# A change to a kernel

A Trainium2 kernel in raw Bass. Each change is traced through the code before it is run; then its result is given, and at the end why.

## The inputs

From the reference program:

~~~python
kernel_name = 'mk_vit_tower_cls_d1_tok_img1024_r4_459782'
~~~

The reference program's inputs, by name, type and shape:

~~~text
x: float32 [16, 96, 96, 3]
cls_tok: float32 [1, 1, 256]
L0_tok_W_proj: float32 [256, 768]
L0_tok_b_proj: float32 [256]
L0_tok_pos_emb: float32 [36, 256]
L0_attn_W_qkv: float32 [256, 768]
L0_attn_b_qkv: float32 [768]
L0_attn_W_out: float32 [256, 256]
L0_attn_b_out: float32 [256]
L0_ffn_w_red: float32 [256, 16]
L0_ffn_wg: float32 [8, 16]
L0_ffn_w1: float32 [8, 256, 1024]
L0_ffn_b1: float32 [8, 1024]
L0_ffn_w2: float32 [8, 1024, 256]
L0_ffn_b2: float32 [8, 256]
~~~

## The kernel

This version passes the check below. Parts that the changes do not touch are left out, as marked.

~~~python
from contextlib import ExitStack
import numpy as np
import concourse.bass as bass
from concourse import mybir
ALU = mybir.AluOpType
ACT = mybir.ActivationFunctionType
F32 = mybir.dt.float32
BF16 = mybir.dt.bfloat16
U32 = mybir.dt.uint32
I32 = mybir.dt.int32
AX = mybir.AxisListType
B, PATCHES, D, HEADS, DH = 16, 36, 256, 16, 16
S = PATCHES + 1
T = B * S
P = 128
NT = -(-T // P)
TP = NT * P
# ... lines 18 to 23 left out
PAIRS = B // 2
ROW_B = 64
ROWS = ROW_B + S
# ... lines 27 to 29 left out
GH = 3
CH = -(-HEADS // GH)
GS = GH * S
VW = DH + 1
VI = HEADS * VW
HALF = T // 2
HALF_T = -(-HALF // P)
E, F = 8, 1024
FT = F // P
OVF = (T + E * (P - 1)) // P - E
RING = 4
FIRST = D + 2 * P
EPS = 1e-5
WARM = 4
# ... lines 44 to 50 stand in the diff
_at = 0
for _name, _n in (("ident", P), ("kmask", HQ), ("vmask", 2 * HEADS), ("revidx", E), ("revval", NT * E),
                  ("thr", OVF), ("tri", E * E), ("tilenum", OVF), ("tilerow", OVF), ("pow", 2), ("tok", NT), ("norow", 1),
                  ("patch", NT)):
    _F[_name] = (_at, _at + _n)
    _at += _n
NF = _at
_B = {}
_at = 0
for _name, _n in (("seat", ROW_B), ("causal", HS), ("ones", P), ("before", P), ("base", NT * E)):
    _B[_name] = (_at, _at + _n)
    _at += _n
NB = _at
PROJ_AT = {-(-min(P * (j + 1), T) // (2 * S)) - 1 + 3: j for j in range(NT)}
STEPS = max(PROJ_AT) + 1
LAST = PAIRS - 1
SPLIT = ((0, 32), (32, S))
VALUES_AT = (0, 1, 2, 2, 6)
DV = D + E
def constants():
# ... lines 71 to 78 left out
    put("revidx", E - np.arange(E)[None])
    tok = p[:, None] + P * np.arange(NT)[None]
    put("revval", ((tok < T)[:, :, None] * (E - np.arange(E))[None, None]).reshape(P, -1))
# ... lines 82 to 101 left out
    iota = (APART * (1 + slot // P) + slot % P).astype(np.float32).reshape(1, ONCHIP * P)
    return cf, cb.astype(np.dtype("bfloat16")), iota
def vit_tower(nc, embed_in, places_in, b_proj, w_qkv, b_qk, b_v, w_out, w_out_t, b_out, b_out_c, wg, w_red_t, w1, b1, w2, b2,
              cf_d, cb_d, iota_d, out):
    ctx = ExitStack()
    with ctx:
# ... lines 108 to 116 left out
        def C(name):
            a, b = _F[name]
            return cf[:, a:b]
# ... lines 120 to 122 left out
        ident = C("ident")
        iota = sb("iota", [P, ONCHIP * P])
# ... lines 125 to 148 left out
        bo = sb("bo", [P, E])
        std = sb("std", [P, NT])
# ... lines 151 to 158 left out
        place32 = wide[:, 0:NT * ONCHIP * P].rearrange("p (j s) -> p j s", j=NT)
# ... lines 160 to 167 left out
        veps = sb("veps", [P, NT])
        rstd = sb("rstd", [P, NT])
        stats2 = sb("stats2", [P, NT, 6])
        mv2 = sb("mv2", [P, NT, 2])
        veps2 = sb("veps2", [P, NT])
        rstd2 = sb("rstd2", [P, NT])
        shift2 = sb("shift2", [P, NT])
        hz = sb("hz", [P, NT, ROW])
        nil = sb("nil", [P, ROW])
        xn = hz[:, :, D:2 * D]
        hG = h[:, :, D:D + E]
        blank = nil[:, 0:D].bitcast(BF16)
        hz_id = hz[:, :, :].bitcast(U32)[:, :, 2 * D]
        hz_score = hz[:, :, 2 * D + 1]
        lg = sb("lg", [P, NT, E])
        lmax = sb("lmax", [P, NT])
        prio = sb("prio", [P, NT, E])
        best = sb("best", [P, NT])
        hotb = sb("hotb", [P, NT, E], BF16)
        low = sb("low", [P, NT, E])
        elow = sb("elow", [P, NT, E])
        esum = sb("esum", [P, NT])
        rtmp = sb("rtmp", [P, NT, E])
        key = sb("key", [P, NT])
# ... lines 192 to 210 left out
        more = wide[:, NT * ONCHIP * P:NT * ONCHIP * P + (E - RING) * ROW].rearrange("p (r n) -> p r n", r=E - RING)
        gt = late(2 * FT * P).rearrange("p (b f n) -> p b f n", b=2, f=FT)
        xt = late(2 * KD * P).rearrange("p (b k n) -> p b k n", b=2, k=KD)
        yout = pos[:, 0:2, :]
        hsum = sb("hsum", [P, 2, D])
        def row_of(t):
            r = t % E
            return rows[:, r, :] if r < RING else more[:, r - RING, :]
        w1s = sb("w1s", [P, RING, KD, F])
        w2s = sb("w2s", [P, RING, FT, D])
        vrow = hz[:, :, 0:D]
        v3 = [w[0:GS, RING - 1, :, :].rearrange("p a b -> p (a b)").rearrange("p (b d) -> p b d", d=D)
              for w in (w1s, w2s)]
        ps = ctx.enter_context(nc.psum_tensor("ps", [P, 8, 512], F32))
# ... lines 225 to 231 stand in the diff
        bo_ps = ps[:, 6, 40:40 + E]
        xg = hz[:, :, D:DV]
        def o_bank(u):
            return BO if u < LAST - 1 else LAST - u
        names = """loaded_rest loaded_pos loaded_bproj loaded_iota pos_ready loaded_cf loaded_cb loaded_wqkv loaded_wout loaded_bqk
            loaded_bv loaded_bout loaded_b1 loaded_b2 loaded_wg loaded_wred
            embedded h_saved veps_ready rstd_ready xn_ready xnt_ps xnt_ready vrow_ps vrow_ready vrow_stored
# ... lines 239 to 246 stand in the diff
            meta_ready
            dve_chain""".split()
        q = {n: sem(n) for n in names}
        loaded_emb = [sem(f"loaded_emb{k}") for k in range(KE)]
        loaded_v = [sem(f"loaded_v{g}") for g in range(2)]
        loaded_w = [sem(f"loaded_w{r}") for r in range(RING)]
        scattered = [sem(f"scattered{b}") for b in range(2)]
        gathered = [sem(f"gathered{t}") for t in range(E)]
        block = ctx.enter_context(nc.Block())
        def tile_of(t):
            b1t = b1s[:, t, :] if t < E else b1o[:, t - E, :]
            b2t = b2s[:, t, :] if t < E else b2o[:, t - E, :]
            return t % RING, b1t, b2t
        @block.sync
        def _(sp):
# ... lines 262 to 269 left out
            sp.dma_start(woutt[:, :, :], w_out_t.rearrange("(k p) n -> p k n", p=P)).then_inc(q["loaded_woutt"], 16)
# ... lines 271 to 278 left out
            sp.dma_start(of_expert[0:P, :, :], nil[:, :].unsqueeze(1).to_broadcast([P, E, ROW]))\
              .then_inc(q["slots_cleared"], 16)
            for g, (j0, j1) in enumerate(((0, HALF_T), (HALF_T, NT))):
                sp.wait_ge(q["vrow_ready"], j1)
                sp.dma_start(v_d[j0 * P:j1 * P, :].rearrange("(j p) d -> p j d", p=P), vrow[:, j0:j1, :])\
# ... lines 284 to 289 left out
            sp.dma_start(iota[:, :], iota_d.partition_broadcast(P).rearrange("p o n -> p (o n)"))\
              .then_inc(q["loaded_iota"], 16)
# ... lines 292 to 296 left out
            sp.wait_ge(q["v_ready"], PAIRS)
# ... lines 298 to 307 left out
            with sp.If(n > 0):
                for t in range(E):
                    sp.wait_ge(gathered[t], 16)
                for i in range(OVF):
                    sp.dma_start(of_expert[(i + 1) * P:(i + 2) * P, :, :], nil[:, :].unsqueeze(1).to_broadcast([P, E, ROW]))\
# ... lines 313 to 333 left out
        def _(act):
# ... lines 335 to 338 left out
            act.dma_start(bqk[:, :], b_qk).then_inc(q["loaded_bqk"], 16)
            act.dma_start(bv[:, :], b_v).then_inc(q["loaded_bv"], 16)
            act.dma_start(boutc[:, :], b_out_c).then_inc(q["loaded_boutc"], 16)
            def save_turned(j):
                act.wait_ge(q["xnt_ps"], j + 1)
                nc.scalar.activation(xnt[:, :, j * P:(j + 1) * P],
                                     ps[:, 5 + 2 * (j % 2), 0:KD * P].rearrange("p (k n) -> p k n", k=KD),
                                     ACT.Copy).then_inc(q["xnt_ready"], 1)
            def save_values(j):
                act.wait_ge(q["vrow_ps"], j + 1)
                nc.scalar.activation(hz[:, j, 0:DV], ps[:, VALUES_AT[j], 0:DV], ACT.Copy).then_inc(q["vrow_ready"], 1)
            def second_rows(j):
                act.wait_ge(q["veps2_ready"], j + 1)
                nc.scalar.activation(hz[:, j, 0:D], ps[:, PROJ_BANK[j], 0:D], ACT.Copy)
# ... lines 353 to 358 stand in the diff
                    m = nc.scalar.activation(kbd[:, 1, a * B // 2:(a + 1) * B // 2, hd, :],
                                             ps[:, QK_BANK[a][1], 0:HALF].rearrange("p (b s) -> p b s", s=S),
                                             ACT.Identity, bias=bkm[:, hd:hd + 1], scale=C("kmask")[:, hd:hd + 1])
                m.then_inc(q["k1_ready"], 1)
            def second_queries(a):
                act.wait_ge(q["qk_ps"], 4 * a + 4)
                nc.scalar.activation(qt[:, 1, a * HALF:(a + 1) * HALF], ps[:, QK_BANK[a][3], 0:HALF],
                                     ACT.Identity, bias=bqs[:, 1:2], scale=DH ** -0.5).then_inc(q["q1_ready"], 1)
            def exponentials(u):
                act.wait_ge(q["shifted_ready"], u + 1)
                nc.scalar.activation(probs[:, u % 2, 0:ALLS], probs[:, u % 2, 0:ALLS], ACT.Exp).then_inc(q["probs_ready"], 1)
            save_turned(0)
            save_turned(1)
            save_values(0)
# ... lines 373 to 386 left out
            def save_output(u):
                act.wait_ge(q["ot_ps"], u + 1)
                for c in range(KD):
                    src = ps[:, o_bank(u), VI + c * ROWS:VI + c * ROWS + 2 * ROW_B].rearrange("p (a s) -> p a s", a=2)[:, :, 0:S]
                    nc.scalar.activation(ot[:, c, u * 2 * S:(u + 1) * 2 * S].rearrange("p (a s) -> p a s", a=2),
                                         src, ACT.Identity, bias=bv[:, c:c + 1]).then_inc(q["ot_ready"], 1)
            def save_probs(u):
                if u >= 2:
                    act.wait_ge(q["o_ps"], u - 1)
                for half in range(2):
                    act.wait_ge(q["probst_ps"], 2 * u + half + 1)
                    nc.scalar.activation(probst[:, u % 2, half * GH * ROWS:(half + 1) * GH * ROWS],
                                         ps[0:GS, BP + half, 0:GH * ROWS], ACT.Copy).then_inc(q["probst_ready"], 1)
            def weigh(j):
                act.wait_ge(q["rstd2_ready"], j + 1)
                nc.scalar.activation(elow[:, j, :], low[:, j, :], ACT.Exp, scale=rstd2[:, j:j + 1],
                                     accum_out=esum[:, j:j + 1]).then_inc(q["esum_ready"], 1)
            for i in range(1, PAIRS):
                if i >= 3:
                    save_output(i - 3)
                save_probs(i - 1)
# ... lines 408 to 428 stand in the diff
                b1t = tile_of(t)[1]
                if t >= 2:
                    act.wait_ge(q["y_ps"], t - 1)
                for f in range(FT):
                    if f % 4 == 0:
                        act.wait_ge(q["hidden_ps"], 2 * t + f // 4 + 1)
                    nc.scalar.activation(gt[:, t % 2, f, :],
                                         ps[:, 2 * (t % 2) + f // 4, (f % 4) * P:(f % 4 + 1) * P],
                                         ACT.Gelu, bias=b1t[:, f:f + 1]).then_inc(q["gelu_ready"], 1)
            for t in range(E):
                gelu(t)
            act.wait_ge(q["meta_ready"], 1)
            n = act.value_load(meta[0:1, 2 * OVF:2 * OVF + 1], min_val=0, max_val=OVF)
# ... lines 442 to 446 left out
        def _(pe):
# ... lines 448 to 451 left out
            for _ in range(WARM):
                nc.tensor.matmul(ps[:, BZ, :], blank[:, 0:P], blank, start=True, stop=True)
            for k in range(KE - 3):
# ... lines 455 to 459 left out
                if k == 1:
                    pe.wait_ge(q["wgn_ready"], 1)
                    nc.tensor.transpose(ps[0:16, BZ, 0:E], wgn[:, :], ident[0:E, 0:E]).then_inc(q["wgnt_ps"], 1)
                if k == KE - 4:
                    pe.wait_ge(q["wgnt_ready"], 1)
                    pe.wait_ge(q["wred_ready"], 1)
                    for c in range(KD):
                        m = nc.tensor.matmul(ps[:, BZ, 16 + c * E:16 + (c + 1) * E], wredt[:, c * P:(c + 1) * P],
# ... lines 468 to 471 left out
            for j in range(NT):
# ... lines 473 to 475 left out
                if j == NT - 2:
                    pe.wait_ge(q["gc_ready"], 1)
                    pe.wait_ge(q["loaded_woutt"], 16)
                    for c in range(KD):
                        for k in range(KD):
                            nc.tensor.matmul(wg_ps[:, c, :], woutt[:, k, c * P:(c + 1) * P], Gc[:, k, :],
                                             start=(k == 0), stop=(k == KD - 1))
                    pe.wait_ge(q["loaded_boutc"], 16)
                    for k in range(KD):
                        m = nc.tensor.matmul(bo_ps, boutc[:, k:k + 1].to_broadcast([P, P]), Gc[:, k, :],
                                             start=(k == 0), stop=(k == KD - 1))
                    m.then_inc(q["wg_ps"], 1)
# ... lines 488 to 494 left out
            def value_rows(j):
# ... lines 496 to 498 left out
                elif j == HALF_T:
                    pe.wait_ge(q["vrow_ready"], HALF_T)
                else:
                    pe.wait_ge(q["wg_ready"], 1)
                for k in range(KD):
                    m = nc.tensor.matmul(ps[:, VALUES_AT[j], 0:DV], xnt[:, k, j * P:(j + 1) * P],
# ... lines 505 to 512 left out
            def scores(u):
# ... lines 514 to 517 left out
                if u == PAIRS // 2:
# ... lines 519 to 548 left out
            pe.wait_ge(q["vrow_ready"], HALF_T - 1)
# ... lines 550 to 559 left out
            pe.wait_ge(q["vrow_ready"], NT)
            keys_or_queries(1, 1)
            def transposed(u):
                pe.wait_ge(q["probs_ready"], u + 1)
                for half in range(2):
                    if u >= 1:
                        pe.wait_ge(q["probst_ready"], 2 * (u - 1) + half + 1)
                    for g in range(GH):
                        at = (half * GH + g) * GS
                        m = nc.tensor.transpose(ps[0:GS, BP + half, g * ROWS:(g + 1) * ROWS],
                                                probs[:, u % 2, at:at + GS], ident[0:ROWS, 0:ROWS])
                    m.then_inc(q["probst_ps"], 1)
            def attend(u):
                pe.wait_ge(q["v_ready"], u + 1)
                if u == 0:
                    pe.wait_ge(q["k1_ready"], 2)
                elif u < LAST - 1:
                    pe.wait_ge(q["ot_ready"], KD * u)
                for g in range(CH):
                    if g % GH == 0:
                        pe.wait_ge(q["probst_ready"], 2 * u + g // GH + 1)
                    n = min(GH, HEADS - g * GH) * VW
                    for a, w in ((0, ROW_B), (1, S)):
                        col = (2 * u + a) * VI + g * GH * VW
                        at = g * ROWS + a * ROW_B
                        m = nc.tensor.matmul(ps[a * ROW_B:a * ROW_B + w, o_bank(u), g * GH * VW:g * GH * VW + n],
                                             probst[:, u % 2, at:at + w], vbd[:, col:col + n], start=True, stop=True)
                m.then_inc(q["o_ps"], 1)
            def turned(u):
                pe.wait_ge(q["o_ready"], u + 1)
                for c in range(KD):
                    m = nc.tensor.transpose(ps[:, o_bank(u), VI + c * ROWS:VI + (c + 1) * ROWS],
                                            o[:, u % 2, c * P:(c + 1) * P], ident[0:ROWS, 0:ROWS])
                m.then_inc(q["ot_ps"], 1)
            def project(j):
                for k in range(KD):
                    m = nc.tensor.matmul(ps[:, PROJ_BANK[j], 0:DV], ot[:, k, j * P:(j + 1) * P], wout[:, k, :],
                                         start=(k == 0 and j < BY_PE), stop=(k == KD - 1))
# ... lines 598 to 609 stand in the diff
                                     hotb[:, i, :].unsqueeze(1).to_broadcast([P, j1 - a, E]), start=False, stop=False)
                nc.tensor.matmul(part, CB("before"), hotb[:, j0:j1, :].rearrange("p j e -> p (j e)"),
                                 start=False, stop=True).then_inc(q["cum_ps"], 1)
            def dispatch(j):
                if j < BY_PE:
# ... lines 615 to 626 stand in the diff
                if i >= 3:
                    turned(i - 3)
                transposed(i - 1)
                if i == 1:
                    pe.wait_ge(q["k0_ready"], 2)
                    keys_or_queries(1, 2)
                if i >= 2:
                    attend(i - 2)
                if i == 2:
                    pe.wait_ge(q["q0_ready"], 2)
                    keys_or_queries(1, 3)
                if i in PROJ_AT:
                    j = PROJ_AT[i]
                    if j == 0:
# ... lines 641 to 676 stand in the diff
                    pe.wait_ge(q["xt_ready"], t - ONCHIP - 1)
                for k in range(KD):
                    m = nc.tensor.transpose(ps[:, 6 + t % 2, k * P:(k + 1) * P],
                                            row_of(t)[:, D + k * P:D + (k + 1) * P], ident)
                m.then_inc(q["xt_ps"], 1)
            def hidden(t):
                r = t % RING
                pe.wait_ge(loaded_w[r], 32 * (t // RING + 1) + (32 if t >= E else 0))
                if t == 0:
                    pe.wait_ge(q["count_ready"], 1)
                if t < ONCHIP:
                    pe.wait_ge(q["soon0_ready"], t + 1)
                    pe.wait_ge(q["soon1_ready"], t + 1)
                else:
# ... lines 691 to 730 left out
        def _(dve):
            chain = [0]
            def link(ins):
                chain[0] += 1
                ins.then_inc(q["dve_chain"], 1)
                dve.wait_ge(q["dve_chain"], chain[0])
# ... lines 737 to 740 left out
            link(V.tensor_tensor(wgsq[:, :], wgs[:, :], wgs[:, :], ALU.mult))
            V.tensor_reduce(wgv[:, 0:1], wgsq[:, :], AX.X, ALU.add).then_inc(q["wg_sq"], 1)
            dve.wait_ge(q["wg_norm"], 1)
            link(V.tensor_scalar(wgv[:, 2:3], wgv[:, 1:2], 1e-4, None, ALU.max))
            link(V.reciprocal(wgv[:, 3:4], wgv[:, 2:3]))
            V.tensor_scalar(wgn[:, :], wgs[:, :], wgv[:, 3:4], None, ALU.mult).then_inc(q["wgn_ready"], 1)
            def norm_stats(src, st, m, ve, j, signal):
                link(V.bn_stats(st[:, j, :], src))
                link(V.bn_aggr(m[:, j, :], st[:, j, :]))
                V.tensor_scalar(ve[:, j:j + 1], m[:, j, 1:2], EPS, None, ALU.add).then_inc(signal, 1)
            def norm_apply(dst, src, m, rs, j):
                return V.tensor_scalar(dst, src, m[:, j, 0:1], rs[:, j:j + 1], ALU.subtract, ALU.mult)
            V.memset(nil[:, 2 * D + 1:ROW], 0.0).then_inc(q["nil_ready"], 1)
            V.tensor_copy(nil[:, :].bitcast(U32)[:, 2 * D:2 * D + 1], C("norow")).then_inc(q["nil_ready"], 1)
            V.tensor_copy(hz_id, C("tok")).then_inc(q["ids_ready"], 1)
            dve.wait_ge(q["loaded_wred"], 16)
            link(V.tensor_reduce(wmean[:, 0:1], wredt[:, :], AX.X, ALU.add))
            link(V.tensor_scalar(wmean[:, 1:2], wmean[:, 0:1], -1.0 / D, None, ALU.mult))
            V.tensor_scalar(wredt[:, :], wredt[:, :], wmean[:, 1:2], None, ALU.add).then_inc(q["wred_ready"], 1)
            dve.wait_ge(q["wgnt_ps"], 1)
            V.tensor_copy(wgnt[:, :], ps[0:16, BZ, 0:E]).then_inc(q["wgnt_ready"], 1)
            dve.wait_ge(q["g_ps"], 1)
            V.tensor_copy(Gc, ps[:, BZ, 16:16 + KD * E].rearrange("p (k e) -> p k e", e=E)).then_inc(q["gc_ready"], 1)
            dve.wait_ge(q["loaded_bqk"], 16)
            V.tensor_scalar(bkm[:, :], C("kmask"), bqk[:, KD + 1:KD + 2], None, ALU.mult)
            V.tensor_scalar(bqs[:, :], bqk[:, 0:KD], DH ** -0.5, None, ALU.mult).then_inc(q["bqs_ready"], 1)
            dve.wait_ge(q["loaded_bproj"], 16)
            dve.wait_ge(q["loaded_pos"], 16)
            for j in range(NT):
                V.scalar_tensor_tensor(pos[:, j, :], bproj[:, :], C("patch")[:, j:j + 1], pos[:, j, :],
                                       ALU.mult, ALU.add).then_inc(q["pos_ready"], 1)
            for j in range(NT + 1):
                if j < NT:
                    dve.wait_ge(q["embedded"], j + 1)
                    dve.wait_ge(q["pos_ready"], j + 1)
                    V.tensor_tensor(h[:, j, 0:D], ps[:, j, 0:D], pos[:, j, :], ALU.add).then_inc(q["h_saved"], 1)
                    dve.wait_ge(q["h_saved"], j + 1)
                    norm_stats(h[:, j, 0:D], stats, mv, veps, j, q["veps_ready"])
                if j:
                    dve.wait_ge(q["rstd_ready"], j)
                    norm_apply(xn[:, j - 1, :], h[:, j - 1, 0:D], mv, rstd, j - 1).then_inc(q["xn_ready"], 1)
            def first_keys(a):
                dve.wait_ge(q["qk_ps"], 4 * a + 1)
                for hd in range(HQ):
                    m = V.tensor_scalar(kbd[:, 0, a * B // 2:(a + 1) * B // 2, hd, :],
                                        ps[:, QK_BANK[a][0], 0:HALF].rearrange("p (b s) -> p b s", s=S),
                                        bqk[:, KD:KD + 1], C("kmask")[:, hd:hd + 1], ALU.add, ALU.mult)
                m.then_inc(q["k0_ready"], 1)
            def first_queries(a):
                dve.wait_ge(q["qk_ps"], 4 * a + 3)
                V.tensor_scalar(qt[:, 0, a * HALF:(a + 1) * HALF], ps[:, QK_BANK[a][2], 0:HALF],
                                DH ** -0.5, bqs[:, 0:1], ALU.mult, ALU.add).then_inc(q["q0_ready"], 1)
            def softmax_top(u):
                s3 = ps[0:ROWS, 2 * (u % 2):2 * (u % 2) + 2, 0:2 * QS].rearrange("p r (h s) -> p r h s", s=S)
                dve.wait_ge(q["scores_ps"], u + 1)
                link(V.tensor_reduce(negmax[:, u % 2, :].rearrange("p (r h) -> p r h", r=2), s3, AX.X, ALU.max, negate=True))
                if u >= 2:
                    dve.wait_ge(q["probst_ps"], 2 * (u - 1))
                V.tensor_tensor(probs[:, u % 2, 0:ALLS].rearrange("p (r h s) -> p r h s", r=2, s=S), s3,
                                negmax[:, u % 2, :].rearrange("p (r h) -> p r h", r=2).unsqueeze(3)
                                .to_broadcast([ROWS, 2, HH, S]), ALU.add).then_inc(q["shifted_ready"], 1)
            def own_logits(j):
# ... lines 803 to 826 stand in the diff
                                            low[:, of, :].rearrange("p j e -> p (j e)"), 0.0,
                                            C("revval")[:, j0 * E:j1 * E], ALU.is_equal, ALU.mult))
# ... lines 829 to 844 stand in the diff
            def weighted(u):
                o3 = ps[0:ROWS, o_bank(u), 0:VI].rearrange("p (h w) -> p h w", w=VW)
                dve.wait_ge(q["o_ps"], u + 1)
                link(V.reciprocal(rsum[:, u % 2, :], o3[:, :, DH:VW].rearrange("p h w -> p (h w)")))
                if u >= 2:
                    dve.wait_ge(q["ot_ps"], u - 1)
                V.tensor_tensor(o[:, u % 2, :].rearrange("p (h w) -> p h w", w=DH), o3[:, :, 0:DH],
                                rsum[:, u % 2, :].unsqueeze(2).to_broadcast([ROWS, HEADS, DH]), ALU.mult)\
                    .then_inc(q["o_ready"], 1)
            dve.wait_ge(q["wg_ps"], 1)
            V.tensor_copy(WG, wg_ps)
            V.tensor_copy(bo[:, :], bo_ps).then_inc(q["wg_ready"], 1)
            dve.wait_ge(q["bqs_ready"], 1)
            first_keys(0)
            first_queries(0)
            softmax_top(0)
            first_keys(1)
            for i in range(1, PAIRS):
# ... lines 863 to 904 stand in the diff
                                     C("thr").unsqueeze(1).to_broadcast([P, E, OVF]), ALU.is_gt))
                link(V.tensor_reduce(novf[:, :], over[:, :, :], AX.X, ALU.add))
                link(V.tensor_tensor(pre[:, :, :], C("tri").rearrange("p (a b) -> p a b", b=E),
                                     novf[:, :].unsqueeze(1).to_broadcast([P, E, E]), ALU.mult))
                link(V.tensor_reduce(incl[:, :], pre[:, :, :], AX.X, ALU.add))
                link(V.tensor_tensor(tcmp[:, :, :], incl[:, :].unsqueeze(1).to_broadcast([P, OVF, E]),
                                     C("tilenum").unsqueeze(2).to_broadcast([P, OVF, E]), ALU.is_le))
                link(V.tensor_reduce(teid[:, :], tcmp[:, :, :], AX.X, ALU.add))
                V.tensor_scalar(meta[:, 0:OVF], teid[:, :], float(E - 1), None, ALU.min)
                V.tensor_copy(meta[:, 2 * OVF:2 * OVF + 1], incl[:, E - 1:E])
                link(V.tensor_tensor(obefore[:, :, :], tcmp[:, :, :], novf[:, :].unsqueeze(1).to_broadcast([P, OVF, E]), ALU.mult))
                link(V.tensor_reduce(obase[:, :], obefore[:, :, :], AX.X, ALU.add))
                link(V.scalar_tensor_tensor(orow[:, :], teid[:, :], float(APART), C("tilerow"), ALU.mult, ALU.add))
                link(V.scalar_tensor_tensor(orow[:, :], obase[:, :], -float(P), orow[:, :], ALU.mult, ALU.add))
# ... lines 919 to 926 left out
            def result(t):
# ... lines 928 to 930 left out
                V.scalar_tensor_tensor(hsum[:, t % 2, :], b2t, score, row_of(t)[:, 0:D],
                                       ALU.mult, ALU.add).then_inc(q["hsum_ready"], 1)
# ... lines 933 to 936 left out
                V.scalar_tensor_tensor(yout[:, t % 2, :], ps[:, 4 + t % 2, 0:D], score,
                                       hsum[:, t % 2, :], ALU.mult, ALU.add).then_inc(q["y_ready"], 1)
# ... lines 939 to 956 left out
        def _(pool):
            pool.memset(qt[:, :, T:TP], 0.0)
            pool.memset(hz[:, :, 2 * D + 2:ROW], 0.0)
# ... lines 960 to 964 left out
            pool.tensor_tensor(wgv[:, 1:2], wgv[:, 0:1], C("pow")[0:E, 1:2], ALU.pow).then_inc(q["wg_norm"], 1)
            for j in range(NT):
                pool.wait_ge(q["veps_ready"], j + 1)
                pool.tensor_tensor(rstd[:, j:j + 1], veps[:, j:j + 1], C("pow")[:, 0:1], ALU.pow)\
# ... lines 969 to 971 left out
            pool.tensor_copy(
                vbd[:, :].rearrange("p (a h w) -> p a h w", a=PAIRS, w=VW)[:, :, :, DH],
                C("vmask")[0:GS, :].unsqueeze(1).to_broadcast([GS, PAIRS, 2 * HEADS])).then_inc(q["v_zeroed"], 1)
            pool.wait_ge(q["loaded_bout"], 16)
            for j in range(NT):
                pool.wait_ge(q["xn_ready"], j + 1)
                pool.tensor_tensor(h[:, j, 0:D], h[:, j, 0:D], bout[:, :], ALU.add).then_inc(q["hb_ready"], 1)
            pool.wait_ge(q["v_zeroed"], 2)
            for u in range(PAIRS):
                g = u // (PAIRS // 2)
                b0 = 2 * u - g * PAIRS
                pool.wait_ge(loaded_v[g], 16 * GH * len(SPLIT))
                pool.tensor_tensor(
# ... lines 985 to 1002 stand in the diff
                                        bounds_check=(E + 1) * APART - 1, oob_is_err=False).then_inc(q["spread"], 16)
            def scatter(t):
                pool.wait_ge(q["y_ready"], t + 1)
                pool.indirect_dma_start(out, bass.IndirectOffsetOnAxis(row_of(t).bitcast(U32)[:, 2 * D:2 * D + 1], 0), yout[:, t % 2, :], None,
                                        bounds_check=T - 1, oob_is_err=False).then_inc(scattered[t % 2], 16)
            pool.wait_ge(q["ids_ready"], 1)
# ... lines 1009 to 1015 stand in the diff
            for t in range(E):
                scatter(t)
            pool.wait_ge(q["meta_ready"], 1)
            n = pool.value_load(meta[0:1, 2 * OVF:2 * OVF + 1], min_val=0, max_val=OVF)
            with pool.If(n > 0):
                pool.wait_ge(q["spill_cleared"], 16 * OVF)
                for j in range(NT):
                    spread(j)
            for i in range(OVF):
                with pool.If(n > i):
                    scatter(E + i)
                    pool.wait_ge(scattered[i % 2], 16 * ((E + i) // 2 + 1))
_OUT = ((B, S, D), "float32")
def kernel(**inputs):
# ... lines 1030 to 1037 left out
    places = np.zeros((TP, D), np.float32)
    places[:T] = np.tile(rows, (B, 1))
# ... lines 1040 to 1043 left out
    cf, cb, iota = constants()
    arrays = {
        "embed_in": emb.reshape(KE, P, TP + D),
        "places": places.reshape(NT, P, D).transpose(1, 0, 2),
# ... lines 1048 to 1063 left out
        "const_iota": iota,
# ... lines 1065 to 1072 left out
~~~

## The check

Each version is built for the chip and then run in the instruction-level simulator with its race detector on. The run must end, and the outputs must be finite and agree with the reference within bounds. A version can fail by a data race, a semaphore race, a deadlock, NaN or inf, wrong values, a read of memory that it has not written, or a refusal by the build. The simulator fills memory that was never written with NaN and refuses most reads of bytes that still belong to an earlier tile.

## Change 1, to the kernel above

~~~diff
--- before.py
+++ after.py
@@ -44,7 +44,9 @@
 NOROW = 1024
 APART = 1024
 BY_PE = 3
-EARLY = 3
+PARTS = ((0, 2), (2, 4), (4, 5))
+BY_POOL = 2
+ORDER = (1, 0, 3, 2, 4)
 ROW = 2 * D + 128
 ONCHIP = 2
 _F = {}
@@ -225,7 +227,7 @@
         BP, BO, BZ = 4, 6, 7
         QK_BANK = ((3, 4, 0, 1), (7, 6, 7, 7))
         BC, BIN, BX = 3, 0, ((6, 5), (BZ, 4))
-        PROJ_BANK = (BZ, BZ, BZ, 1, 2)
+        PROJ_BANK = (BZ, BZ, BZ, 2, 1)
         cum = ps[:, BC, 0:NT * E]
         cntp = ps[:, BIN, 240:240 + E]
         wg_ps = ps[:, 6, 16:16 + KD * E].rearrange("p (c e) -> p c e", e=E)
@@ -239,8 +241,8 @@
             wg_sq wg_norm wgn_ready wgnt_ps wgnt_ready wred_ready g_ps bqs_ready
             qk_ps k0_ready k1_ready q0_ready q1_ready v_zeroed v_ready pads_ready blank_ready wg_ready
             scores_ps shifted_ready lg_ready probs_ready probst_ps probst_ready o_ps o_ready ot_ps ot_ready
-            hb_ready proj_ps veps2_ready rstd2_ready shift2_ready h2_ready z_pool z_act
-            loaded_woutt loaded_boutc gc_ready wg_ps hg_ready
+            hb_ready std_ready proj_ps veps2_ready rstd2_ready shift2_ready proj_saved h2_pool h2_ready lg_pool low_ready z_pool z_act
+            loaded_woutt loaded_boutc gc_ready wg_ps xg_ready hg_ready
             hot_ready keyu_ready esum_ready score_ready cum_ps place32_dve
             nil_ready slots_cleared ids_ready spread spill_cleared soon_ps soon0_ready soon1_ready count_ps count_ready hsum_ready
             xt_ps xt_ready hidden_ps gelu_ready y_ps y_ready
@@ -353,6 +355,10 @@
                 act.wait_ge(q["shift2_ready"], j - BY_PE + 1)
                 nc.scalar.activation(hz[:, j, D:2 * D], ps[:, PROJ_BANK[j], 0:D], ACT.Identity,
                                      bias=shift2[:, j:j + 1], scale=rstd2[:, j:j + 1]).then_inc(q["z_act"], 1)
+            def save_projection(j):
+                act.wait_ge(q["hg_ready"], 1)
+                act.wait_ge(q["proj_ps"], j + 1)
+                nc.scalar.activation(hz[:, j, 0:DV], ps[:, PROJ_BANK[j], 0:DV], ACT.Copy).then_inc(q["proj_saved"], 1)
             def second_keys(a):
                 act.wait_ge(q["qk_ps"], 4 * a + 2)
                 for hd in range(HQ):
@@ -408,21 +414,25 @@
                 exponentials(i)
                 if i == 2:
                     second_queries(1)
+                if i in PROJ_AT:
+                    save_projection(PROJ_AT[i])
+            save_probs(LAST)
             save_output(PAIRS - 3)
-            save_probs(LAST)
-            for u in range(PAIRS - 2, PAIRS):
-                save_output(u)
+            save_output(PAIRS - 2)
             act.wait_ge(q["hot_ready"], 1)
-            for j in range(EARLY):
-                weigh(j)
-            for j in range(BY_PE, NT):
-                second_rows(j)
+            weigh(0)
+            save_output(LAST)
+            weigh(1)
+            second_rows(3)
+            act.wait_ge(q["hot_ready"], 2)
+            weigh(2)
+            second_rows(4)
+            weigh(3)
             for t in range(ONCHIP):
                 act.wait_ge(q["soon_ps"], KD * t + 1)
                 nc.scalar.activation(xt[:, t, 0, :], ps[:, BX[t][0], 0:P], ACT.Copy).then_inc(q["soon0_ready"], 1)
-            act.wait_ge(q["hot_ready"], 2)
-            for j in range(EARLY, NT):
-                weigh(j)
+            act.wait_ge(q["low_ready"], 1)
+            weigh(4)
             nc.scalar.activation(spare[:, :], low[:, 0, 0:1], ACT.Gelu)
             act.wait_ge(q["loaded_b1"], 16)
             def gelu(t):
@@ -598,12 +608,13 @@
                 m.then_inc(q["proj_ps"], 1)
             def own_row(j):
                 pe.wait_ge(q["hb_ready"], j + 1)
-                pe.wait_ge(q["hg_ready"], j + 1)
+                pe.wait_ge(q["hg_ready"], 1)
                 nc.tensor.matmul(ps[:, PROJ_BANK[j], 0:DV], ident, h[:, j, :], start=True, stop=False)
-            def count_before(j0, j1):
+            def count_before(p):
+                j0, j1 = PARTS[p]
                 part = cum[:, j0 * E:j1 * E]
                 nc.tensor.matmul(part, CB("ones"), CB("base")[:, j0 * E:j1 * E], start=True, stop=False)
-                pe.wait_ge(q["hot_ready"], 1 if j0 == 0 else 2)
+                pe.wait_ge(q["hot_ready"], p + 1)
                 for i in range(j1 - 1):
                     a = max(i + 1, j0)
                     nc.tensor.matmul(cum[:, a * E:j1 * E], CB("ones"),
@@ -615,12 +626,13 @@
                     pe.wait_ge(q["z_pool"], j + 1)
                 else:
                     pe.wait_ge(q["z_act"], j - BY_PE + 1)
-                pe.wait_ge(q["place32_dve"], j + 1)
+                pe.wait_ge(q["place32_dve"], ORDER.index(j) + 1)
                 for t in range(ONCHIP):
                     for k in range(KD):
                         m = nc.tensor.matmul(ps[:, BX[t][k], 0:P], hz[:, j, D + k * P:D + (k + 1) * P],
-                                             place32[:, j, t * P:(t + 1) * P], start=(j == 0), stop=(j == NT - 1))
-                        if j == NT - 1:
+                                             place32[:, j, t * P:(t + 1) * P],
+                                             start=(j == ORDER[0]), stop=(j == ORDER[-1]))
+                        if j == ORDER[-1]:
                             m.then_inc(q["soon_ps"], 1)
             for i in range(1, PAIRS):
                 scores(i)
@@ -641,36 +653,37 @@
                         pe.wait_ge(q["loaded_wout"], 16)
                         pe.wait_ge(q["q1_ready"], 2)
                     else:
-                        pe.wait_ge(q["h2_ready"], j)
+                        pe.wait_ge(q["proj_saved"], j)
                     pe.wait_ge(q["ot_ready"], KD * (i - 2))
                     project(j)
             attend(PAIRS - 2)
+            transposed(LAST)
+            own_row(3)
+            count_before(0)
             turned(PAIRS - 3)
-            transposed(LAST)
+            attend(LAST)
             turned(PAIRS - 2)
-            pe.wait_ge(q["h2_ready"], 2)
-            pe.wait_ge(q["lg_ready"], 2)
+            pe.wait_ge(q["proj_saved"], BY_POOL)
             pe.wait_ge(q["ot_ready"], KD * (PAIRS - 2))
             project(2)
-            attend(LAST)
             pe.wait_ge(q["ot_ready"], KD * (PAIRS - 1))
-            own_row(3)
             project(3)
             turned(LAST)
             own_row(4)
-            count_before(0, EARLY)
             pe.wait_ge(q["ot_ready"], KD * PAIRS)
             project(4)
-            pe.wait_ge(q["h2_ready"], BY_PE)
-            for j in range(EARLY - 1):
-                dispatch(j)
-            count_before(EARLY, NT)
-            dispatch(EARLY - 1)
+            pe.wait_ge(q["h2_ready"], 1)
+            pe.wait_ge(q["lg_ready"], 1)
+            dispatch(1)
+            count_before(1)
+            dispatch(0)
+            dispatch(3)
+            count_before(2)
+            dispatch(2)
             for j in range(NT):
                 m = nc.tensor.matmul(cntp, CB("ones"), hotb[:, j, :], start=(j == 0), stop=(j == NT - 1))
             m.then_inc(q["count_ps"], 1)
-            for j in range(EARLY, NT):
-                dispatch(j)
+            dispatch(4)
             def turn_rows(t):
                 pe.wait_ge(gathered[t % E], 16 * (t // E + 1))
                 if t >= ONCHIP + 2:
@@ -803,24 +816,30 @@
                 dve.wait_ge(q["proj_ps"], j + 1)
                 src = ps[:, PROJ_BANK[j], D:DV]
                 if j < BY_PE:
-                    dve.wait_ge(q["hg_ready"], j + 1)
+                    dve.wait_ge(q["hg_ready"], 1)
                     V.tensor_tensor(lg[:, j, :], src, hG[:, j, :], ALU.add).then_inc(q["lg_ready"], 1)
                 else:
                     V.tensor_copy(lg[:, j, :], src).then_inc(q["lg_ready"], 1)
+            def own_sum(j):
+                dve.wait_ge(q["proj_ps"], j + 1)
+                dve.wait_ge(q["hb_ready"], j + 1)
+                V.tensor_tensor(hz[:, j, 0:D], ps[:, PROJ_BANK[j], 0:D], h[:, j, 0:D], ALU.add).then_inc(q["h2_ready"], 1)
             def second_norm(j):
-                dve.wait_ge(q["proj_ps"], j + 1)
-                src = ps[:, PROJ_BANK[j], 0:D]
-                if j < BY_PE:
-                    dve.wait_ge(q["hb_ready"], j + 1)
-                    V.tensor_tensor(hz[:, j, 0:D], src, h[:, j, 0:D], ALU.add).then_inc(q["h2_ready"], 1)
-                    dve.wait_ge(q["h2_ready"], j + 1)
-                    src = hz[:, j, 0:D]
-                norm_stats(src, stats2, mv2, veps2, j, q["veps2_ready"])
+                if j < BY_POOL:
+                    dve.wait_ge(q["h2_pool"], j + 1)
+                elif j < BY_PE:
+                    dve.wait_ge(q["h2_ready"], j - BY_POOL + 1)
+                else:
+                    dve.wait_ge(q["proj_ps"], j + 1)
+                norm_stats(hz[:, j, 0:D] if j < BY_PE else ps[:, PROJ_BANK[j], 0:D], stats2, mv2, veps2, j, q["veps2_ready"])
             def choose(j0, j1):
                 shape = [P, j1 - j0, E]
                 over_e = lambda ap: ap[:, j0:j1].unsqueeze(2).to_broadcast(shape)
                 of = slice(j0, j1)
-                dve.wait_ge(q["lg_ready"], j1)
+                if j0 < BY_POOL:
+                    dve.wait_ge(q["lg_pool"], j1)
+                else:
+                    dve.wait_ge(q["lg_ready"], j1 - BY_POOL)
                 link(V.tensor_reduce(lmax[:, of], lg[:, of, :], AX.X, ALU.max))
                 link(V.tensor_tensor(low[:, of, :], lg[:, of, :], over_e(lmax), ALU.subtract))
                 link(V.scalar_tensor_tensor(prio[:, of, :].rearrange("p j e -> p (j e)"),
@@ -829,16 +848,27 @@
                 link(V.tensor_reduce(best[:, of], prio[:, of, :], AX.X, ALU.max))
                 V.tensor_tensor(hotb[:, of, :], C("revidx").unsqueeze(1).to_broadcast(shape), over_e(best), ALU.is_equal)\
                     .then_inc(q["hot_ready"], 1)
-            def keys(part, j0, j1):
+            def choose_last(j):
+                dve.wait_ge(q["lg_ready"], j - BY_POOL + 1)
+                src = lg[:, j, :]
+                link(V.tensor_reduce(lmax[:, j:j + 1], src, AX.X, ALU.max))
+                link(V.scalar_tensor_tensor(prio[:, j, :], src, lmax[:, j:j + 1], C("revval")[:, j * E:(j + 1) * E],
+                                            ALU.is_equal, ALU.mult))
+                link(V.tensor_reduce(best[:, j:j + 1], prio[:, j, :], AX.X, ALU.max))
+                V.tensor_scalar(hotb[:, j, :], C("revidx"), best[:, j:j + 1], None, ALU.is_equal).then_inc(q["hot_ready"], 1)
+            def lowered(j):
+                V.tensor_scalar(low[:, j, :], lg[:, j, :], lmax[:, j:j + 1], None, ALU.subtract)\
+                    .then_inc(q["low_ready"], 1)
+            def keys(part):
+                j0, j1 = PARTS[part]
                 dve.wait_ge(q["hot_ready"], part + 1)
                 dve.wait_ge(q["cum_ps"], part + 1)
                 link(V.tensor_tensor(rtmp[:, j0:j1, :], cum[:, j0 * E:j1 * E].rearrange("p (j e) -> p j e", e=E),
                                      hotb[:, j0:j1, :], ALU.mult))
                 link(V.tensor_reduce(key[:, j0:j1], rtmp[:, j0:j1, :], AX.X, ALU.add))
-            def places(j0, j1):
-                for j in range(j0, j1):
-                    V.tensor_scalar(place32[:, j, :], iota[:, :], key[:, j:j + 1], None, ALU.is_equal)\
-                        .then_inc(q["place32_dve"], 1)
+            def places(j):
+                V.tensor_scalar(place32[:, j, :], iota[:, :], key[:, j:j + 1], None, ALU.is_equal)\
+                    .then_inc(q["place32_dve"], 1)
             def scores_of(j0, j1):
                 dve.wait_ge(q["esum_ready"], j1)
                 V.reciprocal(hz_score[:, j0:j1], esum[:, j0:j1]).then_inc(q["score_ready"], 1)
@@ -863,42 +893,44 @@
                 softmax_top(i)
                 if i == 1:
                     first_queries(1)
+                if i == LAST:
+                    choose(0, 2)
                 if i >= 2:
                     weighted(i - 2)
                 if i == 2:
-                    V.tensor_tensor(std[:, :], veps[:, :], rstd[:, :], ALU.mult)
-                    dve.wait_ge(q["vrow_ready"], NT)
-                if 3 <= i:
-                    V.scalar_tensor_tensor(hG[:, i - 3, :], xg[:, i - 3, :], std[:, i - 3:i - 2], bo[:, :], ALU.mult, ALU.add)\
-                        .then_inc(q["hg_ready"], 1)
-                if i == 5:
-                    own_logits(0)
+                    V.tensor_tensor(std[:, :], veps[:, :], rstd[:, :], ALU.mult).then_inc(q["std_ready"], 1)
+                if i == 6:
                     second_norm(0)
             weighted(PAIRS - 2)
-            own_logits(1)
+            dve.wait_ge(q["loaded_iota"], 16)
+            keys(0)
+            places(1)
             second_norm(1)
+            weighted(LAST)
+            places(0)
+            own_sum(2)
             own_logits(2)
-            choose(0, EARLY)
-            weighted(LAST)
             second_norm(2)
-            dve.wait_ge(q["loaded_iota"], 16)
-            keys(0, 0, EARLY)
-            places(0, EARLY)
             own_logits(3)
             second_norm(3)
+            choose(2, 4)
             own_logits(4)
-            choose(EARLY, NT)
             second_norm(4)
-            keys(1, EARLY, NT)
-            places(EARLY, NT)
+            keys(1)
+            places(3)
+            choose_last(4)
+            places(2)
+            keys(2)
+            places(4)
             V.tensor_copy(keyu[:, :], key[:, :]).then_inc(q["keyu_ready"], 1)
+            lowered(4)
             dve.wait_ge(q["count_ps"], 1)
             V.tensor_copy(cnt[:, :], cntp).then_inc(q["count_ready"], 1)
-            scores_of(0, EARLY)
+            scores_of(0, BY_PE)
             for t in range(ONCHIP):
                 dve.wait_ge(q["soon_ps"], KD * (t + 1))
                 V.tensor_copy(xt[:, t, 1, :], ps[:, BX[t][1], 0:P]).then_inc(q["soon1_ready"], 1)
-            scores_of(EARLY, NT)
+            scores_of(BY_PE, NT)
             dve.wait_ge(q["count_ready"], 1)
             def overflow():
                 link(V.tensor_tensor(over[:, :, :], cnt[:, :].unsqueeze(2).to_broadcast([P, E, OVF]),
@@ -985,18 +1017,45 @@
                     vbd[:, 2 * u * VI:2 * (u + 1) * VI].rearrange("p (h w) -> p h w", w=VW)[:, :, 0:DH],
                     v3[g][:, b0:b0 + 2, :].rearrange("p a (h w) -> p (a h) w", w=DH),
                     C("vmask")[0:GS, :].unsqueeze(2).to_broadcast([GS, 2 * HEADS, DH]), ALU.mult).then_inc(q["v_ready"], 1)
-            for j in range(NT):
+            pool.wait_ge(q["vrow_ready"], NT)
+            pool.wait_ge(q["wg_ready"], 1)
+            pool.wait_ge(q["std_ready"], 1)
+            pool.tensor_tensor(rtmp[:, :, :], xg[:, :, :], std[:, :].unsqueeze(2).to_broadcast([P, NT, E]), ALU.mult)\
+                .then_inc(q["xg_ready"], 1)
+            pool.wait_ge(q["xg_ready"], 1)
+            pool.tensor_tensor(hG, rtmp[:, :, :], bo[:, :].unsqueeze(1).to_broadcast([P, NT, E]), ALU.add)\
+                .then_inc(q["hg_ready"], 1)
+            pool.wait_ge(q["hg_ready"], 1)
+            pool.wait_ge(q["hb_ready"], NT)
+            for j in range(BY_POOL):
+                pool.wait_ge(q["proj_saved"], j + 1)
+                pool.tensor_tensor(lg[:, j, :], hz[:, j, D:DV], hG[:, j, :], ALU.add).then_inc(q["lg_pool"], 1)
+                pool.tensor_tensor(hz[:, j, 0:D], hz[:, j, 0:D], h[:, j, 0:D], ALU.add).then_inc(q["h2_pool"], 1)
+            def inverse(j):
                 pool.wait_ge(q["veps2_ready"], j + 1)
                 pool.tensor_tensor(rstd2[:, j:j + 1], veps2[:, j:j + 1], C("pow")[:, 0:1], ALU.pow)\
                     .then_inc(q["rstd2_ready"], 1)
                 pool.wait_ge(q["rstd2_ready"], j + 1)
-                if j < BY_PE:
-                    pool.wait_ge(q["h2_ready"], j + 1)
-                    pool.tensor_scalar(hz[:, j, D:2 * D], hz[:, j, 0:D], mv2[:, j, 0:1], rstd2[:, j:j + 1],
-                                       ALU.subtract, ALU.mult).then_inc(q["z_pool"], 1)
+            def normalised(j):
+                if j < BY_POOL:
+                    pool.wait_ge(q["h2_pool"], j + 1)
                 else:
-                    pool.tensor_scalar(shift2[:, j:j + 1], mv2[:, j, 0:1], rstd2[:, j:j + 1], -1.0, ALU.mult, ALU.mult)\
-                        .then_inc(q["shift2_ready"], 1)
+                    pool.wait_ge(q["h2_ready"], j - BY_POOL + 1)
+                pool.tensor_scalar(hz[:, j, D:2 * D], hz[:, j, 0:D], mv2[:, j, 0:1], rstd2[:, j:j + 1],
+                                   ALU.subtract, ALU.mult).then_inc(q["z_pool"], 1)
+            def shift_of(j):
+                pool.tensor_scalar(shift2[:, j:j + 1], mv2[:, j, 0:1], rstd2[:, j:j + 1], -1.0, ALU.mult, ALU.mult)\
+                    .then_inc(q["shift2_ready"], 1)
+            inverse(0)
+            normalised(0)
+            inverse(1)
+            normalised(1)
+            inverse(2)
+            inverse(3)
+            shift_of(3)
+            normalised(2)
+            inverse(4)
+            shift_of(4)
             def spread(j):
                 n = P if j < NT - 1 else TAIL
                 pool.indirect_dma_start(slot_d, bass.IndirectOffsetOnAxis(keyu[0:n, j:j + 1], 0), hz[0:n, j, :], None,
@@ -1009,7 +1068,7 @@
             pool.wait_ge(q["slots_cleared"], 16)
             pool.wait_ge(q["keyu_ready"], 1)
             for j in range(NT):
-                pool.wait_ge(q["score_ready"], 1 if j < EARLY else 2)
+                pool.wait_ge(q["score_ready"], 1 if j < BY_PE else 2)
                 if j >= BY_PE:
                     pool.wait_ge(q["z_act"], j - BY_PE + 1)
                 spread(j)
~~~

### Trace

1. Hunks in order.
- Constants: EARLY goes; PARTS, BY_POOL=2 and ORDER=(1,0,3,2,4) arrive.
- PROJ_BANK[3], [4] swap to banks 2, 1.
- Semaphores added: std_ready, proj_saved, h2_pool, lg_pool, low_ready, xg_ready.
- ACT: save_projection (bank 7 to hz[:, j, 0:264]); new tail order.
- PE: own_row, count_before and dispatch re-indexed; tail reordered.
- DVE: own_sum split out; second_norm, choose, choose_last, lowered, keys, places; new schedule.
- Pool: computes hG through rtmp, lg[0..1], h2 for rows 0..1, then inverse/normalised/shift_of; spread thresholds.

2. Numbers. B=16 gives PAIRS=8, LAST=7, S=37, T=592, NT=5. PROJ_AT is {4:0, 6:1, 8:2, 9:3, 10:4}; the loops end at i=7, so j=0 and 1 project inside them and j=2..4 in the tail. o_bank is 6 for u<6, 1 for u=6, 0 for u=7. Scores use banks 0,1 for even u and 2,3 for odd u.

3. May `save_projection(0)` overwrite hz[:, 0, 0:264], which held vrow (stored by DMA) and xg? It first waits `hg_ready` 1. Pool signals that after the whole `v_ready` loop, which waited for both loaded_v groups read back from v_d, and after the xg read, closed by `pool.wait_ge(q["xg_ready"], 1)`. Both old uses are over.

4. Can ACT stall for ever at i=4 on hg_ready? Pool needs vrow_ready 5, wg_ready, std_ready. PE already waits vrow_ready 5 before its loop; wg_ready comes before DVE's loop; std_ready is at DVE i=2 after `weighted(0)`, which needs attend(0) from PE i=2. None of these needs ACT past i=4, so there is no cycle.

5. New Pool operands: xg, std, bo, rtmp, hG, hz, h, lg are all SBUF, so the rule in the Trainium skill's PSUM page that GpSimd cannot touch PSUM is kept. The bo copy carries wg_ready; std carries std_ready. rtmp is later written by DVE `keys(0)`, which follows `choose(0, 2)` and its `lg_pool` 2, behind hg_ready. hb_ready 5 precedes the h reads. The lg add and the in-place h2 add touch disjoint columns.

6. Bank 7 (projections 0, 1, 2): project(1) waits proj_saved 1, project(2) waits `BY_POOL`=2. DVE no longer reads bank 7 for rows 0 and 1. Row 2 is read by own_sum and own_logits(2), and PE waits h2_ready 1 and lg_ready 1 before dispatch(1) writes bank 7. Closed.

7. own_row(3) moved early into bank 2, the bank of scores(7). Is the softmax still reading? `transposed(LAST)` comes first and waits probs_ready 8; that follows shifted_ready 8, the end of softmax_top(7). The matmul opens with start=True and project(3) continues with start False, since j is not below BY_PE. No other start occurs in bank 2 between them. own_row(4) takes bank 1, held by output 6: PE waited ot_ready 14 before project(3), so save_output(6) is over.

8. attend(7) moved ahead of turned(6), into bank 0. softmax_top(6) finished before transposed(6). probst slot 1 is written after o_ps 6, and attend waits probst_ready 15 and 16. ACT's save_probs(7) now precedes save_output(5) and needs only transposed(7), already issued. That also frees banks 4 and 5 for dispatch.

9. cum in bank 3. count_before(0): base over columns 0:16, then i=0 adds hotb[0] to 8:16, then the "before" matmul. Part 1: i=0,1 cover 16:32, i=2 covers 24:32. Part 2: i=0..3 cover 32:40. Each start clears the bank's bits but not data, and the finished parts are never accumulated again. The first matmul of each part precedes its hot_ready wait: could it collide with DVE reading the previous part? count_before(1) follows dispatch(1), which waits place32_dve 1, issued after `keys(0)` and its links. count_before(2) follows dispatch(3), waiting 3, after keys(1). The collision has no opening.

10. Place order: DVE issues places 1, 0, 3, 2, 4, matching ORDER.index+1 = 1, 2, 3, 4, 5. z_pool follows 0, 1, 2: dispatch(1) waits 2, dispatch(0) 1, dispatch(2) 3. z_act is 1 for row 3 and 2 for row 4. start falls on j=1 and stop plus soon_ps on j=4, in four separate banks. Bank 6 is free because ot_ready 12 covers save_output(5).

11. Counters with shifted bases. lg_ready runs rows 2, 3, 4 as 1, 2, 3: choose(2, 4) waits 2, choose_last(4) waits 3. h2_ready has one increment, row 2 waiting 1. hot_ready increments three times, for parts 0 to 2. veps2 and rstd2 advance 0..4 in order. Every one of these semaphores has a single incrementing engine.

12. Tail cycle hunt.
- PE count_before(0) needs choose(0, 2), which needs lg_pool 2 from proj_saved 2 (i=6 on ACT). DVE runs choose before weighted(5), which turned(5) needs; that is consistent.
- DVE keys(0) needs cum_ps 1, already issued before turned(6).
- second_norm(1) needs h2_pool 2 only. weighted(7) then feeds turned(7).
- ACT weigh(0) needs rstd2 1, from second_norm(0) at DVE i=6. weigh(1) follows save_output(7) and needs second_norm(1), earlier on DVE.
- count_before(2) needs choose_last(4), before places(2) on DVE, while dispatch(2) comes after it on PE.
- weigh(4) needs low_ready after keys(2); DVE scores_of(3, 5) comes after lowered(4) and needs only soon_ps and esum 5.
No cycle is found.

13. low and hotb: choose links the low subtraction before hot_ready, so weigh(0..3) read written data. Row 4's low is written by lowered(4), whose lmax was linked. `(src == lmax) * revval` equals the old low==0 form. On padded rows best is 0 and revidx is at least 1, so hotb is zero.

14. PSUM readers: second_rows(3) waits veps2_ready 4, after DVE's last read of bank 2; second_rows(4) waits 5, likewise for bank 1. cntp in bank 0 follows ot_ready 16. The later hidden tiles in banks 0 to 3 follow dispatch(4), which waited z_act 2 and place 5, and count_ready.

15. spread reads hz on the Pool queue. Rows 0 and 1 h2 were awaited through h2_pool; normalised(2) precedes inverse(4), whose rstd2_ready 5 self-wait stands behind it. Rows 3 and 4 wait z_act. score thresholds match scores_of(0, 3) and (3, 5).

16. places(1) now writes place32, a view of `wide`, before attend(7) rather than after it. Some of what else `wide` holds is in left-out lines, so an alias with live data cannot be excluded there, and no printed line shows one.

17. Weighing: every traced wait closes. The riskiest new access is ACT overwriting hz[:, j, 0:264] over vrow and xg, closed by `act.wait_ge(q["hg_ready"], 1)`; next is count_before(1) beside keys(0), closed by the place32_dve wait. The unseen extent of `wide` is the residual doubt. The forecast is a pass.

Verdict before the run: it passes the check (chance of passing: 83 in 100).

### Result

The version passed the check. It also gave the right result on a Trainium2 chip.

## Why change 1 passed

A near version failed with a data race:

~~~text
PsumBankConflict: PSUM bank conflict (core 0): DVE READ(ps) and the earlier Activation READ(ps) both use PSUM bank 1, partitions 0-31, and nothing orders them: the earlier instruction is Activation instruction #75 and engine DVE is only synchronized with Activation instructions through #70.
Prior Instruction I-473 : ACT Activation wait:S[veps2_ready]>=5 out=[dt.float32@hz_set+2560:[[3200, 128], [1, 256]]] in=[dt.float32@ps_set+512:[[4096, 128], [1, 256]], 0, 1, 0] func=ActivationFunctionType.Copy 
[cut]
~~~

From that version to this one:

~~~diff
--- before.py
+++ after.py
@@ -850,6 +850,6 @@
                     .then_inc(q["hot_ready"], 1)
             def choose_last(j):
-                dve.wait_ge(q["proj_ps"], j + 1)
-                src = ps[:, PROJ_BANK[j], D:DV]
+                dve.wait_ge(q["lg_ready"], j - BY_POOL + 1)
+                src = lg[:, j, :]
                 link(V.tensor_reduce(lmax[:, j:j + 1], src, AX.X, ALU.max))
                 link(V.scalar_tensor_tensor(prio[:, j, :], src, lmax[:, j:j + 1], C("revval")[:, j * E:(j + 1) * E],
@@ -858,5 +858,5 @@
                 V.tensor_scalar(hotb[:, j, :], C("revidx"), best[:, j:j + 1], None, ALU.is_equal).then_inc(q["hot_ready"], 1)
             def lowered(j):
-                V.tensor_scalar(low[:, j, :], ps[:, PROJ_BANK[j], D:DV], lmax[:, j:j + 1], None, ALU.subtract)\
+                V.tensor_scalar(low[:, j, :], lg[:, j, :], lmax[:, j:j + 1], None, ALU.subtract)\
                     .then_inc(q["low_ready"], 1)
             def keys(part):
@@ -915,4 +915,5 @@
             second_norm(3)
             choose(2, 4)
+            own_logits(4)
             second_norm(4)
             keys(1)
~~~

The place most exposed is PSUM bank 1, which holds projection 4. ACT's `second_rows(4)` reads columns 0:D there once `veps2_ready` reaches 5, and `second_norm(4)` raises that count. DVE needs columns D:DV of the same bank for the logits.

Here `own_logits(4)` stands before `second_norm(4)` and copies them to SBUF. `choose_last` then takes `src = lg[:, j, :]`, and `lowered` reads `lg[:, j, :]`. After the fifth increment DVE has no read of projection 4 in bank 1 left.

In the near version both helpers read `ps[:, PROJ_BANK[j], D:DV]`, and both ran after `second_norm(4)`. The message names I-473, an ACT Copy waiting `S[veps2_ready]>=5` on 256 columns from ps+512, which is bank 1 and so `second_rows(4)`, and a DVE read that nothing orders after it. The DVE instruction is cut; likely it is a read of `choose_last` or `lowered`.

The rule is in the message and on the Trainium skill's PSUM page: two engines on one bank and quadrant collide, two reads included, even at disjoint columns. The page measured that on the chip; the near version on a chip is not run. This version also gave the right result there.

The trace in hindsight. Step 14 decided it: `second_rows(4)` waits 5, after DVE's last read of bank 1. It did not spell out that this holds because `choose_last` and `lowered` read `lg`.

One step is false. Step 8 says save_probs(7) "needs only transposed(7), already issued". It also runs `act.wait_ge(q["o_ps"], u - 1)`, a wait for 6, met by attend(5) at PE i=7. Its conclusion stands.

Step 16 overstates an order: no wait puts `places(1)` before attend(7); it follows `weighted(6)` and `count_before(0)`, and is only no longer held behind attend(7). Its doubt rested on left-out lines about `wide`. The passing run shows no alias fault in the simulator, and the chip run gave the right result.

To carry over. When a helper that reads a PSUM bank on VectorE is moved past the increment that lets ScalarE read that bank, check that it reads an SBUF copy taken earlier or is ordered by a wait after ScalarE's read; two reads of one bank and quadrant by two engines that nothing orders collide even at disjoint columns.
